# A change to a kernel

A Trainium2 kernel in raw Bass. Each change is traced through the code before it is run; then its result is given, and at the end why.

## The inputs

From the reference program:

~~~python
kernel_name = 'mk_adaln_d1_jaxref_r4_9c84b6'
~~~

The reference program's inputs, by name, type and shape:

~~~text
L0_attn_X: float32 [4, 512, 512]
L0_attn_W_in: float32 [1536, 512]
L0_attn_b_in: float32 [1536]
L0_attn_W_out: float32 [512, 512]
L0_attn_b_out: float32 [512]
L0_ffn_gate_w: float32 [64, 512]
L0_ffn_gu_w: float32 [64, 256, 512]
L0_ffn_dp_w: float32 [64, 512, 128]
L0_ffn_sh_gate_w: float32 [128, 512]
L0_ffn_sh_up_w: float32 [128, 512]
L0_ffn_sh_down_w: float32 [512, 128]
L0_ffn_sh_gate1_w: float32 [1, 512]
L0_c: float32 [4, 512]
L0_wmod: float32 [512, 3072]
~~~

## The kernel

This version passes the check below. Parts that the changes do not touch are left out, as marked.

~~~python
from contextlib import ExitStack
import numpy as np
import concourse.bass as bass
from concourse import mybir
ALU = mybir.AluOpType
ACT = mybir.ActivationFunctionType
F32 = mybir.dt.float32
BF16 = mybir.dt.bfloat16
I32 = mybir.dt.int32
U32 = mybir.dt.uint32
P = 128
BATCH = 4
SEQ = 512
D = 512
KC = D // P
TPB = SEQ // P
TOKENS = BATCH * SEQ
TILES = TOKENS // P
ROT = D // 2
HALF = ROT // 2
EXPERTS = 64
TOPK = 8
INNER = 128
EV = EXPERTS + 1
GU = 2 * INNER
WROW = KC * GU + D
WSLOTS = 7
FIRST_SLOTS = 9
SLOT_COLS = TOKENS // P
PAIRS = TOKENS * TOPK
XW = D + EXPERTS
ROUND = 8
YBUFS = 4
RING = 4
# ... lines 35 to 48 stand in the diff
SLOT_AT = [q * WROW for q in range(FIRST_SLOTS - 1)] + [12 * WROW]
COLD = EXPERTS
COUNT_AT, SPREAD_AT, ROWS_AT, LIST_AT = 1, 2, 3, 4
BODY = []
SINGLE = []
for e in range(1, EXPERTS + 1):
    BODY += [(e, 0), (e, 1)]
    if e in GROUP_AFTER:
        BODY.append((None, len(SINGLE)))
        SINGLE.append(("group", GROUP_AFTER.index(e)))
    if e in REST_AFTER:
        BODY.append((None, len(SINGLE)))
        SINGLE.append(("rest", REST_AFTER.index(e)))
SINGLES = len(SINGLE)
BODY_TILES = len(BODY)
SINGLE_TILE = [t for t in range(BODY_TILES) if BODY[t][0] is None]
GROUP_TILE = [t for t in SINGLE_TILE if SINGLE[BODY[t][1]][0] == "group"]
REST_TILE = [t for t in SINGLE_TILE if SINGLE[BODY[t][1]][0] == "rest"]
UNIT = []
for t in range(BODY_TILES):
    if BODY[t][0] is None:
        UNIT.append((t,))
    elif BODY[t][1] == 0:
        UNIT.append((t, t + 1))
UNITS = len(UNIT)
SINGLE_UNIT = [u for u in range(UNITS) if len(UNIT[u]) == 1]
REST_UNIT = [u for u in SINGLE_UNIT if UNIT[u][0] in REST_TILE]
assert all(b > a + 1 for a, b in zip(SINGLE_UNIT, SINGLE_UNIT[1:])) and SINGLE_UNIT[0] > LIST_AT
assert all(GROUP_AFTER[i] >= GROUP * (i + 1) for i in range(GROUPS)) and len(GROUP_TILE) == GROUPS
def slot_of_expert(e):
    return e - 1 if e <= FIRST_SLOTS else (e - FIRST_SLOTS - 1) % WSLOTS
SLOT_USES = [sum(slot_of_expert(e) == q for e in range(1, EXPERTS + 1)) for q in range(FIRST_SLOTS)]
def use_of_slot(e):
    return sum(slot_of_expert(f) == slot_of_expert(e) for f in range(1, e + 1))
def next_in_slot(e):
# ... lines 84 to 90 stand in the diff
LATE = TOPK - EARLY
CHUNK = 4
CHUNKS = TILES // CHUNK
ECHUNKS = 3
CHUNK_AT = [EARLY_TILES[0] + 1 + 3 * i for i in range(CHUNKS)]
CHUNK_AT += [EARLY_TILES[1] + 1 + 2 * i for i in range(CHUNKS)]
CHUNK_AT += [EARLY_TILES[2] + 1 + 2 * i for i in range(CHUNKS)]
CHUNK_AT += [EARLY_TILES[3] + i for i in range(2 * CHUNKS)]
ADDED = (EARLY - 1) * CHUNKS - ECHUNKS
BACK = 7
NMOD = 6
LN_EPS = 1e-5
NEG = -3.0e38
FAR = 1 << 22
ROOT_GUESS = 1.8348545e-20
C_ID, C_TRI, C_TRIX = 0, P, 2 * P
C_FLAT = C_TRIX + EV
C_RANK = C_FLAT + COLD
C_PICK = C_RANK + REST
C_GROUP = C_PICK + EXPERTS
C_ROW = C_GROUP + GROUPS
C_NUMBER = C_ROW + COLD
C_BASE = C_NUMBER + 1
C_LATEST = C_BASE + 1
CONSTS = C_LATEST + EARLY
PICKS = [(7, 6, 5), (4, 3), (2, 1), (0,)]
# ... lines 117 to 122 stand in the diff
        self.sem, self.start, self.n = sem, start, 0
    def mark(self, ins):
        ins.then_inc(self.sem, 1)
        self.n += 1
        return self.start + self.n
def build(nc, x_in, w_in, b_col, b_row, w_out, b_out, gates, experts, c_t, w_mod, tables, rope_rows,
          rope_cols, out):
    slots = nc.dram_tensor("slot_table", [P * EXPERTS * SLOT_COLS, 1], I32)
    h2_rows = nc.dram_tensor("h2_rows", [TOKENS, XW], F32)
    y_rows = nc.dram_tensor("y_rows", [PAIRS, D], F32)
    h2t_kept = nc.dram_tensor("h2t_kept", [P, KC * SEQ], F32)
    mod_rows = nc.dram_tensor("mod_rows", [BATCH, NMOD * D], F32)
    ctx = ExitStack()
    with ctx:
        def sb(name, shape, dt=F32):
            return ctx.enter_context(nc.sbuf_tensor(name, shape, dt))
        def sem(name):
            return ctx.enter_context(nc.semaphore(name))
        x = sb("x", [P, TILES * D])
        store = sb("store", [P, 13 * WROW])
        wqkv = store[:, 0:KC * 3 * D]
        front = store[:, KC * 3 * D:KC * 3 * D + KC * NMOD * D]
        region = [front[:, i * KC * D:(i + 1) * KC * D] for i in range(NMOD)]
        wmod = [region[i].rearrange("p (k d) -> p k d", k=KC) for i in (0, 3, 4, 1, 2, 5)]
        hT = region[0].rearrange("p (k s) -> p k s", k=KC)
        qT = region[1].rearrange("p (k s) -> p k s", k=KC)
        woa = region[2].rearrange("p (k s) -> p k s", k=KC)
        kv = region[3].rearrange("p (i d) -> p i d", i=TPB)
        kb, vb, rope_t, res_t = (region[4][:, i * D:(i + 1) * D] for i in range(4))
        rope_q = [region[5][:, D:2 * D], region[5][:, 2 * D:3 * D]]
        shared_w = store[:, 12 * WROW:13 * WROW]
        shared_act = sb("shared_act", [P, SEQ])
        shared_inter = sb("shared_inter", [P, SEQ])
        square_junk = shared_act[:, :]
        win = wqkv.rearrange("p (k e) -> p k e", k=KC)
        down_w = [region[5][:, 3 * D:4 * D]]
        wo = sb("wo", [P, KC, D])
        kcos = sb("kcos", [P, TPB, ROT])
        ksin = sb("ksin", [P, TPB, ROT])
        down_w += [r[:, 2 * i:2 * i + 2, :].rearrange("p a c -> p (a c)") for r, i in ((kcos, 0), (kcos, 1), (ksin, 0))]
        qcos = sb("qcos", [P, SEQ])
        qsin = sb("qsin", [P, SEQ])
        bias_kv = sb("bias_kv", [P, 2, D])
        xn = sb("xn", [P, TPB, D])
        h2 = sb("h2", [P, TPB, D])
        h2T = sb("h2T", [P, KC, SEQ])
        rows_a = sb("rows_a", [P, 3, D])
        rows_b = sb("rows_b", [P, 2, D])
        rows_g = sb("rows_g", [P, BATCH, D])
        gate_w = sb("gate_w", [P, KC, EV])
        const = sb("const", [P, CONSTS])
        ident = const[:, C_ID:C_ID + P]
        tri_bf = sb("tri_bf", [P, P], BF16)
        ones_bf = sb("ones_bf", [P, P], BF16)
        ones1 = sb("ones1", [P, 1])
        heads = sb("heads", [P, 1])
        tbl = sb("tbl", [P, DUMMY_COL + 2], I32)
        spare = sb("spare", [P, D])
        pair = sb("pair", [P, TILES, TOPK], I32)
        first_row = sb("first_row", [P, EXPERTS], I32)
        bqc = sb("bqc", [P, KC])
        cT = sb("cT", [P, KC * BATCH])
        silu_c = sb("silu_c", [P, KC * BATCH])
        firstc = sb("firstc", [P, 2 * KC * BATCH])
        secondc = sb("secondc", [P, 2 * KC * BATCH])
        stats = sb("stats", [P, TPB, 6])
        mean_var = sb("mean_var", [P, TILES, 2])
        rstd = sb("rstd", [P, TILES])
        shift = sb("shift", [P, TILES])
        std = sb("std", [P, TILES])
        stats2 = sb("stats2", [P, TPB, 6])
        mean_var2 = sb("mean_var2", [P, TPB, 2])
        rstd2 = sb("rstd2", [P, TPB])
        shift2 = sb("shift2", [P, TPB])
        ksq = sb("ksq", [P, TPB])
        krn = sb("krn", [P, TPB])
        var = sb("var", [P, 3, TPB])
        corr = sb("corr", [P, 3, TPB])
        asum = sb("asum", [P, KC])
        logit = sb("logit", [P, TPB, EV])
# ... lines 203 to 242 left out
        rank_f = sb("rank_f", [P, REST])
        rank_n = sb("rank_n", [P, REST], I32)
        rank_lane = sb("rank_lane", [P, REST], I32)
        rank_col = sb("rank_col", [P, REST], I32)
        base = sb("base", [P, REST])
        base_f = sb("base_f", [P, REST])
        base_n = sb("base_n", [P, REST], I32)
        addr = sb("addr", [P, REST], I32)
# ... lines 251 to 257 left out
        gid_rest = sb("gid_rest", [P, REST], I32)
        gid_group = sb("gid_group", [P, GROUPS], I32)
        sid_group = sb("sid_group", [P, GROUPS], I32)
        sid_rest = sb("sid_rest", [P, REST], I32)
# ... lines 262 to 384 left out
        s_ws = [sem(f"s_ws{q}") for q in range(FIRST_SLOTS)]
# ... lines 386 to 434 left out
        def part_of(m, g):
            kind, i = SINGLE[m]
            if kind == "group":
                return slice(g * QUARTER, (g + 1) * QUARTER), g * QUARTER, fixed_w[slot_of_expert(GROUP * i + 1 + g)]
            return slice(g * HALF_TILE, (g + 1) * HALF_TILE), g * HALF_TILE, rest_w[g]
        def parts_of(m):
            return [part_of(m, g) for g in range(GROUP if SINGLE[m][0] == "group" else 2)]
# ... lines 442 to 457 left out
        def _(sp):
# ... lines 459 to 505 left out
                sp.wait_ge(s_woa, KC * b)
                sp.wait_ge(s_res, TPB * b)
                load_rows_a(b)
            next_rows_a(1)
            for b in range(BATCH):
                if b == KEPT:
                    sp.wait_ge(s_h2T, KC * (KEPT + 1))
                    sp.dma_start(h2t_kept[:, :], h2T[:, :, :].rearrange("p c s -> p (c s)")).then_inc(s_kept, 16)
                if b == LAST:
                    sp.wait_ge(s_q, KC * BATCH)
                    sp.wait_ge(s_kept, 16)
                    sp.dma_start(hT.rearrange("p c s -> p (c s)"), h2t_kept[:, :]).then_inc(s_kept, 16)
                if b + 2 < BATCH:
                    next_rows_a(b + 2)
                sp.wait_ge(s_h2, TPB * (b + 1))
                sp.dma_start(h2_view[b], h2[:, :, :]).then_inc(s_h2w, 16)
                sp.wait_ge(s_wt, b + 1)
                sp.dma_start(w_view[b], wtok[:, :, :]).then_inc(s_ww, 16)
                if b + 1 < BATCH:
                    load_rows_b(b + 1)
            def load_fixed(e):
                q = slot_of_expert(e)
                sp.dma_start(fixed_w[q], experts[e]).then_inc(s_ws[q], 16)
            by_lane = slots[:, :].rearrange("(p c) w -> p (c w)", p=P)
            def load_table(i):
                a, b = PARTS[i]
                sp.dma_start(tbl[:, a * SLOT_COLS:b * SLOT_COLS], by_lane[:, (a - 1) * SLOT_COLS:(b - 1) * SLOT_COLS]).then_inc(s_tbl[min(i, LAST_PARTS[0])], 16)
            def picks_in(i):
                sp.wait_ge(s_scat_last[i], 16 * TPB * len(PICKS[i]))
            load_fixed(1)
            sp.wait_ge(s_scat[0], 16 * TOPK * TPB * 2)
            sp.wait_ge(s_scat[1], 16 * TOPK * TPB)
            picks_in(0)
            load_table(0)
            load_fixed(2)
            sp.wait_ge(s_ws[1], 16)
            load_fixed(3)
            picks_in(1)
            load_table(1)
            load_fixed(4)
            picks_in(2)
            load_table(2)
            sp.wait_ge(s_shg, KEPT + 1)
            load_fixed(5)
            picks_in(3)
            for i in range(3, len(PARTS)):
                load_table(i)
            for g in range(GROUP):
                sp.dma_start(sid_group[g * QUARTER:(g + 1) * QUARTER, :],
                             by_lane[0:QUARTER, :].rearrange("p (i g c) -> p i g c", g=GROUP, c=SLOT_COLS)[:, :, g, FIXED], allow_slow_non_contiguous=True).then_inc(s_cT, 16)
            sp.wait_ge(s_o, TPB * BATCH)
            load_fixed(6)
            sp.wait_ge(s_shd, TILES)
            load_fixed(7)
            load_fixed(8)
            load_fixed(9)
            def load_rest_gu(n):
                for h in HALVES:
                    e = sp.value_load(rest_e[0:1, 2 * n + h:2 * n + h + 1], min_val=0, max_val=EXPERTS)
                    sp.dma_start(rest_w[h][:, 0:KC * GU], experts[bass.ds(e, 1), :, 0:KC * GU].rearrange("o p w -> (o p) w")).then_inc(s_rest_gu, 16)
            def load_rest_down(n):
                for h in HALVES:
                    e = sp.value_load(rest_e[0:1, 2 * n + h:2 * n + h + 1], min_val=0, max_val=EXPERTS)
                    sp.dma_start(rest_w[h][:, KC * GU:WROW], experts[bass.ds(e, 1), :, KC * GU:WROW].rearrange("o p w -> (o p) w")).then_inc(s_rest_down, 16)
            def read_chunk(j):
                k, c = j // CHUNKS, j % CHUNKS
                landed_upto(sp, EARLY_TILES[k])
                if k:
                    n = j - CHUNKS
                    if n >= ECHUNKS:
                        sp.wait_ge(s_added, CHUNK * (n - ECHUNKS + 1))
                    for i in range(CHUNK):
                        sp.dma_start(next_row[CHUNK * (n % ECHUNKS) + i], y_view[CHUNK * c + i, :, TOPK - 1 - k, :]).then_inc(s_next[n % ECHUNKS], 16)
                else:
                    for i in range(CHUNK):
                        sp.dma_start(early[CHUNK * c + i], y_view[CHUNK * c + i, :, TOPK - 1, :]).then_inc(s_first, 16)
            for t in range(BODY_TILES):
                if t in GROUP_TILE:
                    sp.wait_ge(s_d, t + 1)
                    i = GROUP_TILE.index(t)
# ... lines 586 to 592 stand in the diff
                if t in REST_TILE[:-1]:
                    n = REST_TILE.index(t)
                    sp.wait_ge(s_G, REST_UNIT[n] + 1)
                    load_rest_gu(n + 1)
                    sp.wait_ge(s_d, t + 1)
                    load_rest_down(n + 1)
                for j in range(EARLY * CHUNKS):
                    if CHUNK_AT[j] == t:
                        sp.wait_ge(s_d, t + 1)
                        read_chunk(j)
            for j in range(EARLY * CHUNKS):
                if CHUNK_AT[j] >= BODY_TILES:
                    read_chunk(j)
            used = laps_used(sp)
            landed_upto(sp, BODY_TILES)
            with sp.If(used > 0):
                with sp.Fori(0, COLD) as r:
                    with sp.If(r < used):
                        sp.wait_ge(c_done, r + 1)
                        apart(sp)
                        e = sp.value_load(plan[1][:, bass.ds(r, 1)], min_val=1, max_val=EXPERTS)
                        sp.dma_start(fixed_w[0], experts[bass.ds(e, 1)].rearrange("o p w -> (o p) w")).then_inc(s_ws[0], 16)
                sp.wait_ge(c_done, used + 1)
                apart(sp)
                for k in range(EARLY):
                    if k:
                        sp.wait_ge(s_added, CHUNK * ADDED + TILES * k)
                    for g in range(TILES):
                        sp.dma_start(again[g], y_view[g, :, TOPK - 1 - k, :]).then_inc(s_first, 16)
                sp.wait_ge(s_added, CHUNK * ADDED + TILES * EARLY)
            def read_back(g):
                sp.dma_start(back[g % BACK], y_view[g, :, 0:LATE, :]).then_inc(s_fl[g % BACK], 16)
            for q in range(FIRST_SLOTS):
                sp.wait_ge(s_ws[q], 16 * SLOT_USES[q])
            for g in range(BACK):
                read_back(g)
            for g in range(TILES):
                if g + BACK < TILES:
                    sp.wait_ge(s_ft, g + 1)
                    read_back(g + BACK)
                sp.wait_ge(s_fo, g + 1)
                sp.dma_start(out_view[:, g:g + 1, :], x_tiles[:, g:g + 1, :]).then_inc(s_out, 16)
            sp.wait_ge(s_out, 16 * TILES)
        @block.gpsimd
        def _(pool):
            pool.iota(tbl[:, :], pattern=[[0, DUMMY_COL + 2]], base=PAIRS, channel_multiplier=0).then_inc(s_fill, 1)
            pool.iota(pair[:, :, :], pattern=[[P * TOPK, TILES], [1, TOPK]], base=0, channel_multiplier=TOPK).then_inc(s_fill, 1)
            pool.iota(first_row[:, :], pattern=[[TOKENS, EXPERTS]], base=0, channel_multiplier=0).then_inc(s_fill, 1)
            pool.iota(sid_rest[:, :], pattern=[[0, REST]], base=PAIRS, channel_multiplier=0).then_inc(s_fill, 1)
            def put_pair(b, i, k, done):
                pool.indirect_dma_start(
                    out=slots[:, :], out_offset=bass.IndirectOffsetOnAxis(ap=place[b % 2][:, i, k:k + 1], axis=0),
                    in_=pair[:, b * TPB + i, k:k + 1], in_offset=None).then_inc(done, 16)
            def scatter(b, first, last):
                pool.wait_ge(s_place, b + 1)
                for n in range(first, last):
                    put_pair(b, n // TOPK, n % TOPK, s_scat[b % 2])
            def scatter_picks(i, tiles):
                for k in PICKS[i]:
                    for n in tiles:
                        put_pair(LAST, n, k, s_scat_last[i])
            def landed(b, n):
                pool.wait_ge(s_scat[b % 2], 16 * (TOPK * TPB * (b // 2) + n))
            pool.wait_ge(s_rows_a, 48)
            for i in range(TPB):
                pool.wait_ge(s_xn, i + 1)
                if i:
                    pool.wait_ge(s_res, i)
                pool.tensor_tensor(res_t, rows_a[:, 1, :], xn[:, i, :], ALU.mult).then_inc(s_first_res, 1)
                pool.tensor_tensor(x_at(i), x_at(i), rows_a[:, 2, :], ALU.add).then_inc(s_first_res, 1)
                pool.wait_ge(s_first_res, 2 * i + 2)
                pool.tensor_tensor(x_at(i), x_at(i), res_t, ALU.add).then_inc(s_res, 1)
            pool.wait_ge(s_prefill, 16)
            pool.wait_ge(s_fill, 4)
            for b in range(BATCH - 1):
                for n in range(0, TOPK * TPB, TOPK):
                    scatter(b, n, n + TOPK)
                    landed(b, n + TOPK)
            pool.wait_ge(s_place, LAST + 1)
            scatter_picks(0, range(HT))
# ... lines 673 to 733 left out
            for t in range(BODY_TILES):
                if t == ID_AT:
# ... lines 736 to 740 left out
                if ID_AT <= t < ID_AT + REST:
                    take_ids(t - ID_AT)
# ... lines 743 to 774 left out
        def _(sc):
# ... lines 776 to 897 left out
            def take_x(u):
                for i, n in enumerate(UNIT[u]):
# ... lines 900 to 912 left out
            def weights_of(u):
                if u in SINGLE_UNIT:
                    return
                for t in UNIT[u]:
# ... lines 917 to 922 left out
            for u in range(UNITS):
                if u + 1 < UNITS:
# ... lines 925 to 928 left out
            with sc.If(used > 0):
                with sc.Fori(0, COLD) as r:
                    with sc.If(r < used):
# ... lines 932 to 940 left out
                        sc.wait_ge(s_G, r + UNITS + 1)
# ... lines 942 to 945 left out
        def _(ve):
# ... lines 947 to 1243 left out
            def list_group():
                ve.wait_ge(s_cT, 16 + 16 * GROUP)
                ve.tensor_scalar(gid_group[:, :], sid_group[:, :], TOPK.bit_length() - 1, None,
                                 ALU.logical_shift_right).then_inc(s_gid, 1)
            def list_rest():
                ve.wait_ge(s_scat_last[-1], 16 * TPB * len(PICKS[-1]) + 16 * REST)
# ... lines 1250 to 1353 left out
            def take_rows():
                t0.mark(ve.scalar_tensor_tensor(out=rank_f[:, :], in0=plan_bank[:, 0:REST], scalar=-float(HALF_TILE),
                                                in1=const[:, C_RANK:C_RANK + REST], op0=ALU.mult, op1=ALU.add))
                t0.mark(ve.tensor_copy(base[:, :], plan_bank[:, 24:24 + REST]))
                t0.mark(ve.tensor_scalar(base_f[:, :], plan_bank[:, 24:24 + REST], 0.0, float(FAR), ALU.is_equal, ALU.mult))
# ... lines 1359 to 1377 left out
                step(t0, ve.tensor_scalar(list_f[0], list_f[0], float(DUMMY_COL), None, ALU.min))
                ve.tensor_copy(plan[0], list_f[0]).then_inc(s_plan, 1)
                ve.tensor_copy(plan[1], list_f[1]).then_inc(s_plan, 1)
                ve.wait_ge(s_plan, 3)
            def gated(u):
                ve.wait_ge(s_sl, u + 1)
                if u >= RING:
                    ve.wait_ge(s_d, UNIT[u - RING][-1] + 1)
                if u == COUNT_AT:
                    take_counts()
                if u == SPREAD_AT:
                    take_start()
                if u == ROWS_AT:
                    take_rows()
                if u == LIST_AT:
                    take_listed()
                if u in SINGLE_UNIT:
                    ve.tensor_tensor(inter[u % RING][:, 0:INNER], rest_bank[:, INNER:GU], act[u % 2][:, 0:INNER], ALU.mult).then_inc(s_in, 1)
                else:
                    ve.tensor_tensor(inter[u % RING], pair_bank[u % 2][:, PAIR:2 * PAIR], act[u % 2], ALU.mult).then_inc(s_in, 1)
                if u == COUNT_AT:
                    count_halves()
                if u == SPREAD_AT:
                    place_halves()
                if u == ROWS_AT:
                    addresses()
                if u == LIST_AT:
                    plan_listed()
            def weight_picked(u):
                t = UNIT[u][0]
                s, n = t % ROUND, BODY[t][1]
                ve.wait_ge(s_xg[s], 16 * (t // ROUND + 1))
                if n:
                    ve.wait_ge(s_picked, n)
                kind, i = SINGLE[n]
                of = const[:, C_GROUP + i:C_GROUP + i + 1] if kind == "group" else base[:, i:i + 1]
                ve.scalar_tensor_tensor(out=picked[:, :], in0=const[:, C_PICK:C_PICK + EXPERTS], scalar=of,
                                        in1=xg[s][:, D:XW], op0=ALU.is_equal, op1=ALU.mult,
                                        accum_out=wgt[:, s:s + 1]).then_inc(s_picked, 1)
            def take_y(t):
                ve.wait_ge(s_d, t + 1)
                if BODY[t][0] is None:
                    ve.wait_ge(s_picked, BODY[t][1] + 1)
                else:
                    ve.wait_ge(s_wgt, fixed_upto(t + 1))
                if t >= YBUFS:
                    ve.wait_ge(s_sc[t % YBUFS], 16 * (t // YBUFS))
                ve.tensor_scalar(yb[t % YBUFS], bank[4 + t % 2][:, :], wgt[:, t % ROUND:t % ROUND + 1], None, ALU.mult).then_inc(s_y, 1)
            def take_inter(u):
                ve.wait_ge(s_I, SINGLE_UNIT.index(u) + 1)
                ve.tensor_copy(inter[u % RING][:, P:2 * P], rest_bank[:, GU:GU + P]).then_inc(s_iT, 1)
            def taken(u):
                for b in [u - 2] * (u - 2 in SINGLE_UNIT) + [u - 1] * (1 <= u <= UNITS and u - 1 not in SINGLE_UNIT):
                    for n in UNIT[b]:
                        take_y(n)
            def add_next(m):
                n, g = m // CHUNK, m % TILES
                if m % CHUNK == 0:
                    ve.wait_ge(s_next[n % ECHUNKS], 16 * CHUNK * (n // ECHUNKS + 1))
                if m == 0:
                    ve.wait_ge(s_first, 16 * TILES)
                if m >= TILES:
                    ve.wait_ge(s_added, m - TILES + 1)
                ve.tensor_tensor(early[g], early[g], next_row[m % (CHUNK * ECHUNKS)], ALU.add).then_inc(s_added, 1)
            ADD_AT = [CHUNK_AT[CHUNKS + m // CHUNK] + SOON + m % CHUNK // 2 for m in range(CHUNK * ADDED)]
            def lists(t):
                if t == 6:
                    list_fixed(2)
                if t == 10:
                    list_fixed(3)
                    list_group()
                if t == 12:
                    for i in LAST_PARTS:
                        list_fixed(i)
            added = 0
            for u in range(UNITS):
                for t in UNIT[u]:
                    lists(t)
                if u - 1 in SINGLE_UNIT:
                    take_inter(u - 1)
# ... lines 1458 to 1464 stand in the diff
                    add_next(added)
                    added += 1
            take_inter(UNITS - 1)
            taken(UNITS)
            taken(UNITS + 1)
            while added < CHUNK * ADDED:
                add_next(added)
                added += 1
            used = laps_used(ve)
            with ve.If(used > 0):
                with ve.Fori(0, COLD) as r:
                    with ve.If(r < used):
                        ve.wait_ge(c_done, r + 1)
                        apart(ve)
                        col = ve.value_load(plan[0][:, bass.ds(r, 1)], min_val=0, max_val=DUMMY_COL)
                        for j in range(FIXED):
                            ve.tensor_scalar(gid_cold[:, j:j + 1], tbl[:, bass.ds(col + j, 1)], TOPK.bit_length() - 1, None,
                                             ALU.logical_shift_right).then_inc(s_lists, 1)
                            ve.tensor_copy(sid_cold[:, j:j + 1], tbl[:, bass.ds(col + j, 1)]).then_inc(s_lists, 1)
                        ve.wait_ge(s_sl, r + UNITS + 1)
                        apart(ve)
                        ve.tensor_tensor(inter[0], pair_bank[0][:, PAIR:2 * PAIR], act[0], ALU.mult).then_inc(s_in, 1)
                        for j in range(FIXED):
                            ve.wait_ge(s_d, FIXED * r + BODY_TILES + j + 1)
                            apart(ve)
                            ve.wait_ge(s_wgt, FIXED * r + FIXED * EXPERTS + j + 1)
                            apart(ve)
                            ve.tensor_scalar(yb[j], bank[4 + j][:, :], wgt[:, j:j + 1], None, ALU.mult).then_inc(s_y, 1)
                ve.wait_ge(s_added, CHUNK * ADDED)
                for n in range(ECHUNKS):
                    ve.wait_ge(s_next[n], 16 * CHUNK * (((EARLY - 1) * CHUNKS + ECHUNKS - 1 - n) // ECHUNKS))
                for k in range(EARLY):
                    ve.wait_ge(s_first, 16 * TILES * (k + 2))
                    if k:
                        ve.wait_ge(s_added, CHUNK * ADDED + TILES * k)
                    for g in range(TILES):
                        if k == 0:
                            ve.tensor_copy(early[g], again[g]).then_inc(s_added, 1)
                        elif k < EARLY - 1 or g < TILES - CHUNK * ECHUNKS:
                            ve.tensor_tensor(early[g], early[g], again[g], ALU.add).then_inc(s_added, 1)
                        else:
                            ve.tensor_copy(next_row[(k * TILES - TILES + g) % (CHUNK * ECHUNKS)], again[g]).then_inc(s_added, 1)
                ve.wait_ge(s_added, CHUNK * ADDED + TILES * EARLY)
                ve.nop(nofuse=True)
            ve.wait_ge(s_added, CHUNK * ADDED)
            paired = {}
            def add_last(g):
                m = (EARLY - 2) * TILES + g
                n = m // CHUNK
                ve.wait_ge(s_next[n % ECHUNKS], 16 * CHUNK * (n // ECHUNKS + 1))
                paired[g] = t0.mark(ve.tensor_tensor(early[g], early[g], next_row[m % (CHUNK * ECHUNKS)], ALU.add))
            for g in range(TILES):
                if g in paired:
                    ve.wait_ge(s_v, paired[g])
                ve.wait_ge(s_ft, g + 1)
                step(t0, ve.tensor_tensor(early[g], early[g], sum_bank[g % BACK][:, :], ALU.add))
                step(t0, ve.tensor_tensor(early[g], early[g], rows_g[:, g // TPB, :], ALU.mult))
                ve.tensor_tensor(x_at(g), x_at(g), early[g], ALU.add).then_inc(s_fo, 1)
                if TILES - CHUNK * ECHUNKS <= g + 3 < TILES:
                    add_last(g + 3)
        @block.tensor
        def _(pe):
            pe.wait_ge(s_silu, 1)
            def modulate(m, chunks=range(KC)):
                for k in chunks:
                    if m == 0:
                        pe.wait_ge(s_wmod_part[k], 16)
                    elif k == 0:
                        pe.wait_ge(s_wmod[m], 16)
                    mm = pe.matmul(mod_bank[m], silu_c[:, k * BATCH:(k + 1) * BATCH], wmod[m][:, k, :],
                                   start=(k == 0), stop=(k == KC - 1), tile_position=(0, QUAD if m == 1 else 0))
                if k == KC - 1:
                    mm.then_inc(s_mod, 1)
            def modulate_side_by_side(ms):
                for m in ms:
                    pe.wait_ge(s_wmod[m], 16)
                for k in range(KC):
                    for m in ms:
                        q = (NMOD - 1 - m) * QUAD
                        mm = pe.matmul(mod_bank[m], silu_c[:, k * BATCH:(k + 1) * BATCH], wmod[m][:, k, :],
# ... lines 1545 to 1781 left out
            def turn(u):
                for t in UNIT[u]:
# ... lines 1784 to 1789 left out
            def gate_up(u, w):
                if u >= 2:
                    pe.wait_ge(s_in, u - 1)
                pe.wait_ge(s_xT, UNIT[u][-1] + 1)
# ... lines 1794 to 1799 left out
            def gate_up_single(u):
# ... lines 1801 to 1805 left out
                pe.wait_ge(s_xT, UNIT[u][0] + 1)
# ... lines 1807 to 1811 left out
            def down(u, w):
                pe.wait_ge(s_in, u + 1)
                for i, t in enumerate(UNIT[u]):
# ... lines 1815 to 1818 left out
            def down_single(u):
                t, m = UNIT[u][0], SINGLE_UNIT.index(u)
# ... lines 1821 to 1831 left out
            def plan_step(u):
# ... lines 1833 to 1838 left out
                if u == ROWS_AT:
                    pe.wait_ge(s_past, 2)
                    of_half = inside.rearrange("p (n h) -> p h n", h=2)
                    for h in HALVES:
                        rows = slice(h * HALF_TILE, (h + 1) * HALF_TILE)
                        pe.matmul(plan_bank[rows, 0:REST], start[:, 0:1].to_broadcast([EV, HALF_TILE]), of_half[:, h, :],
                                  start=True, stop=True, tile_position=(0, h * HALF_TILE))
                        pe.matmul(plan_bank[rows, 24:24 + REST], const[0:EV, C_BASE:C_BASE + 1].to_broadcast([EV, HALF_TILE]),
# ... lines 1847 to 1855 left out
            def slot_of(u):
                return fixed_w[slot_of_expert(BODY[UNIT[u][0]][0])]
            def downs(u):
                if u - 2 in SINGLE_UNIT:
                    down_single(u - 2)
                if 1 <= u <= UNITS and u - 1 not in SINGLE_UNIT:
# ... lines 1862 to 1864 left out
            for u in range(UNITS):
                if u + 1 < UNITS:
# ... lines 1867 to 1874 left out
                else:
                    e = BODY[UNIT[u][0]][0]
# ... lines 1877 to 1881 left out
            turn_inter(UNITS - 1)
            downs(UNITS)
            downs(UNITS + 1)
            used = laps_used(pe)
            with pe.If(used > 0):
                with pe.Fori(0, COLD) as r:
                    with pe.If(r < used):
# ... lines 1889 to 1906 left out
                        pe.wait_ge(s_in, r + UNITS + 1)
# ... lines 1908 to 1923 left out
def _constants():
# ... lines 1925 to 1930 left out
    c[:, C_RANK:C_RANK + REST] = (QUARTER + lane % HALF_TILE + HALF_TILE * (lane // HALF_TILE))[:, None] + P * np.arange(REST)[None, :]
    c[:, C_PICK:C_PICK + EXPERTS] = np.arange(EXPERTS) * SLOT_COLS + FIXED
    c[:, C_GROUP:C_GROUP + GROUPS] = (GROUP * np.arange(GROUPS)[None, :] + lane[:, None] // QUARTER) * SLOT_COLS + FIXED
# ... lines 1934 to 1936 left out
    c[:, C_LATEST:C_LATEST + EARLY] = [e * TOKENS for e in EARLY_UPTO[::-1]]
# ... lines 1938 to 1979 left out
~~~

## The check

Each version is built for the chip and then run in the instruction-level simulator with its race detector on. The run must end, and the outputs must be finite and agree with the reference within bounds. A version can fail by a data race, a semaphore race, a deadlock, NaN or inf, wrong values, a read of memory that it has not written, or a refusal by the build. The simulator fills memory that was never written with NaN and refuses most reads of bytes that still belong to an earlier tile. The race detector takes semaphore waits and drains, with what follows from them, as order. Queue order serves between TensorE's matmuls and transposes, except in the row-tile case below; on another engine it does not order a compute instruction's write after an earlier compute instruction's read, whatever the distance. It also counts as data races, when nothing orders them, two engines on one PSUM bank and 32-partition quadrant, reads included; two matmuls from different row tiles of one tiling mode into one bank and quadrant; and two Pool instructions in which different Q7 cores both read or both write the same 16 partitions, the cores being counted from each operand's start partition. A wait on an engine's compute instruction covers its earlier compute instructions. Most reads of SBUF or PSUM bytes last written under another tensor's name are refused, padding included.

## Change 1, to the kernel above

~~~diff
--- before.py
+++ after.py
@@ -35,14 +35,14 @@
 PAIR = 2 * 128
 STORE_BACK = 2
 FIXED = 2
-GROUP = 4
+GROUP = 2
 QUARTER = P // GROUP
 GROUPS = EXPERTS // GROUP
 HALF_TILE = P // 2
 HALVES = range(2)
 CAP = FIXED * P + QUARTER
-GROUP_AFTER = [7, 9] + [GROUP * (i + 1) for i in range(2, GROUPS)]
-REST_AFTER = [18, 22, 26, 30, 34, 38, 42]
+GROUP_AFTER = [7 + i if i < 6 else GROUP * (i + 1) for i in range(GROUPS)]
+REST_AFTER = [17, 25, 33]
 REST = len(REST_AFTER)
 PLACES = 2 * REST
 MOST = 2
@@ -84,7 +84,7 @@
     return min([f for f in range(e + 1, EXPERTS + 1) if slot_of_expert(f) == slot_of_expert(e)], default=None)
 DUMMY_COL = EV * SLOT_COLS
 SOON = 5
-EARLY_UPTO = [44, 52, 56, 60, 60]
+EARLY_UPTO = [42, 50, 56, 58, 60]
 EARLY = len(EARLY_UPTO)
 EARLY_TILES = [GROUP_TILE[e // GROUP - 1] + 1 for e in EARLY_UPTO]
 assert all(e % GROUP == 0 for e in EARLY_UPTO) and REST_TILE[-1] < EARLY_TILES[0]
@@ -117,6 +117,7 @@
 PARTS = [(1, 4), (4, 6), (6, 8), (8, 12), (12, 38), (38, EXPERTS + 1)]
 LAST_PARTS = (4, 5)
 ID_AT = 14
+IDS_UNIT = next(u for u in range(UNITS) if UNIT[u][0] >= ID_AT + REST + 5)
 PART_OF_EXPERT = {e: i for i, (a, b) in enumerate(PARTS) for e in range(a, b)}
 class Tally:
     def __init__(self, sem, start=0):
@@ -586,7 +587,7 @@
                     for e in range(GROUP * i + 1, GROUP * (i + 1) + 1):
                         if next_in_slot(e):
                             load_fixed(next_in_slot(e))
-                    if i == FIRST_SLOTS // GROUP:
+                    if i == (FIRST_SLOTS - 1) // GROUP:
                         sp.wait_ge(s_addr, 2)
                         load_rest_gu(0)
                         load_rest_down(0)
@@ -1458,7 +1459,7 @@
                 if u in SINGLE_UNIT:
                     weight_picked(u)
                 gated(u)
-                if UNIT[u][0] == ID_AT + REST + 5:
+                if u == IDS_UNIT:
                     list_rest()
                 taken(u)
                 while added < CHUNK * ADDED and ADD_AT[added] <= UNIT[u][-1]:
~~~

### Trace

**Step 1. The hunks.**
- Hunk 1: GROUP 4→2, so QUARTER = 64, GROUPS = 32, CAP = 320. GROUP_AFTER = [7,8,9,10,11,12,14,16,…,64]. REST_AFTER = [17,25,33], so REST = 3 and PLACES = 6. This touches `sid_group`, `gid_group`, the rank buffers, `const` columns, unit numbering and `s_cT` counts.
- Hunk 2: EARLY_UPTO = [42,50,56,58,60], which moves CHUNK_AT, ADD_AT and C_LATEST.
- Hunk 3: new name IDS_UNIT.
- Hunk 4: the group index at which SP first loads `rest_w`.
- Hunk 5: `list_rest()` runs at `u == IDS_UNIT`.

**Step 2. Do the build-time asserts hold?** `GROUP_AFTER[i] >= GROUP * (i + 1)`: 7≥2, 8≥4, …, 12≥12, then equality. Tiles: experts 1–7 take 0–13, group 0 is 14, expert 8 is 15–16, group 1 is 17, expert 9 is 18–19, group 2 is 20, then singles 23, 26, 29, 34, 39, rest 42, group 45. Single units start at 7, 9, 11, 13; `b > a + 1` holds with a gap of exactly 2, and 7 > LIST_AT. All EARLY_UPTO are even, and the last rest tile follows expert 33, before EARLY_TILES[0] = 108. No assert refuses.

**Step 3. Are the group shapes and constants consistent?** `by_lane` has 1024 columns; `(i g c)` with g=2, c=16 gives i=32, so each of two DMAs writes `[64, 32]` into `sid_group`, partitions 0–63 and 64–127. All 128 are written. VE waits `16 + 16 * GROUP` = 48, matching the two added increments. C_GROUP uses `lane // QUARTER` = 0 or 1, matching `GROUP * i + 1 + g`. `part_of` gives 64-partition slices at 0 and 64, the same geometry as the rest branch, so the column positions are legal.

**Step 4. Do the rest ranks meet the end of the group part?** C_RANK starts at QUARTER = 64 in column FIXED. The group takes lanes 0–63 of that column. The first half covers 64–127; a second half covers 128–191, the next column's lanes 0–63. There is neither a gap nor a double. `plan_bank[:, 0:3]` and `24:27` stay in the old columns, and CAP moves with QUARTER. Growth is 12 columns in `const` and 16 in each of two int32 tiles, under 200 bytes before the rest buffers shrink; the total cannot be formed from the printed lines.

**Step 5. Can weight loads deadlock?** Expert 10 needs slot 0, freed by group 0 (experts 1,2), tile 14. PE runs `down_single(7)` in `downs(9)`; expert 10 is unit 12. Expert 12 (unit 16) needs group 1, finished in `downs(11)`. Expert 16 (unit 22) needs group 3, tile 23, finished in `downs(15)`. Expert 17 needs expert 10, group 4, tile 26. Expert 64 needs expert 57, group 28, tile 147. All loads precede their need.

**Step 6. Rest weights.** `(FIRST_SLOTS - 1) // GROUP` = 4, group 4 = experts 9,10, after tile 26. Experts 8 (group 3) and 9 are then finished, so the single-use slots 7 and 8 are idle. The definition of `rest_w` is left out. The old formula would now also give 4, so this hunk alters nothing at GROUP = 2. The rest tile itself is 42.

**Step 7. IDS_UNIT.** ID_AT + REST + 5 = 22 is the second tile of expert 10 (21,22); equality would never match. The new search finds tile 23, unit 13. `list_rest` waits `16*TPB*len(PICKS[-1]) + 16*REST`; Pool issues the REST part at t=14–16. By then VE has issued `take_y` through tile 19, from `taken(11)`. Pool's own waits there are left out, but its printed position is seven tiles behind. The first rest tile, 42, comes far later. No cycle is seen.

**Step 8. Does the narrower gap of 2 break pipelining?** Before, singles were at least 3 units apart. At u=9, `downs(9)` does `down_single(7)` (tile 14), then `down(8)` (15, 16); at u=10 nothing; at u=11 tiles 17, 18, 19. Tile order holds, and `taken(u)` has the same condition. PE puts tile 16 in bank 4 after VE reads 14; VE reaches that read once `gated(9)` has its own inputs, which do not depend on tile 16.

`pair_bank[0]` for u=10 waits `s_in` ≥ 9, which covers unit 8.

`wgt`: `weight_picked(11)` writes column 20%8 = 4 after VE read it for tile 12. Queue order would not suffice. But `take_y(16)`, already issued in `taken(9)`, waits `s_sc[0]` for tile 12's scatter, whose data came from that completed read. For u=9, `take_y(13)` similarly covers tile 9. The cover is there.

**Step 9. `rest_bank` at gap 2.** `take_inter(7)` on VE reads columns 256–383 at u=8. `gate_up_single(9)` writes the bank at PE u=9. If it comes ahead of `downs(9)`, as the left-out loop lines would decide, the `s_iT` dependency of `down_single(7)` would come too late to serve it. The Trainium skill's PSUM page says two engines on one bank and quadrant must be kept apart. The lines of `gate_up_single` that would hold its wait are left out, so this is neither closed nor shown broken. The printed assert `b > a + 1` names gap 2 as the supported minimum.

**Step 10. Early reads.** EARLY_TILES = 108, 128, 143, 148, 153. CHUNK_AT = 109,112,115,118; 129,131,133,135; 144,146,148,150; 148…155. Chunk 11 (t=150) now comes after chunks 12 and 13 (t=148, 149). Does that break the ring?

Chunk 12 is n=8, buffer 2, waits `s_added` 24. Chunk 13 is n=9, buffer 0, waits 28, meaning n≤6 was added; chunk 10 (n=6) was issued at 148, added at VE tiles 153–154. Chunk 11 is n=7, buffer 1, waits 20. Chunk 14 (n=10, buffer 1) waits 32 and follows chunk 11 within t=150, since j ascends. Each `s_next` sees its own n in order: 6,9; 7,10; 8,11. VE adds n=7 at tiles 155–156, after chunk 11 was allowed out. No cycle or mixed increment results.

**Step 11. The last reads.** Chunk 16 at t=152 waits for tiles through 152 to land. VE adds it at tiles 157–158, after `take_y(152)` in the unit of 155. Chunk 19 (n=15) waits 52 = CHUNK × ADDED, reachable because n=12 is chunk 16. All CHUNK_AT are below 163. In the body SP has no later weight load to hold up.

**Step 12. Values.** Overflow beyond 320 rows and three rest tiles falls to the printed `used > 0` path, whose counts follow UNITS, BODY_TILES and ADDED. C_LATEST follows EARLY_UPTO. The detection lines are left out.

**Step 13. Weighing.** No printed line fails. The riskiest printed access is the rewrite of `wgt` at gap 2, closed by `ve.wait_ge(s_sc[t % YBUFS], 16 * (t // YBUFS))`. The main remaining doubt is the unseen `rest_bank` wait, a data race if absent; an early-read fallback comes next. The forecast is a pass.

Verdict before the run: it passes the check (chance of passing: 70 in 100).

### Result

The version passed the check. It also gave the right result on a Trainium2 chip.

## Why change 1 passed

A near version deadlocked:

~~~text
DeadlockException: Deadlock detected!
simulate(): machine quiescent with 6 timeline(s) still parked — deadlock:
  The program has branches, so an instruction said to be still to come may never run.
  Core 0: PL is stuck at I-1768 (EventSemaphore, just before kernel.py:692): s_gid (Sem207) is 1 and must be >= 2. Everything found on this core that adds to it has run; DVE I-6456 (TensorScalarPtr, kernel.py:1246) is the last in program order.
[cut]
~~~

From that version to this one:

~~~diff
--- before.py
+++ after.py
@@ -118,4 +118,5 @@
 LAST_PARTS = (4, 5)
 ID_AT = 14
+IDS_UNIT = next(u for u in range(UNITS) if UNIT[u][0] >= ID_AT + REST + 5)
 PART_OF_EXPERT = {e: i for i, (a, b) in enumerate(PARTS) for e in range(a, b)}
 class Tally:
@@ -1459,5 +1460,5 @@
                     weight_picked(u)
                 gated(u)
-                if UNIT[u][0] == ID_AT + REST + 5:
+                if u == IDS_UNIT:
                     list_rest()
                 taken(u)
~~~

The easiest place to break is the build-time test that emits `list_rest()`. With REST = 3, `ID_AT + REST + 5` is 22. The new GROUP_AFTER puts expert 10 on tiles 21 and 22, so no unit has `UNIT[u][0]` equal to 22. The near version's `if UNIT[u][0] == ID_AT + REST + 5:` is therefore false for every u, and the list is never emitted.

Its message fits: Pool stands at an `s_gid` wait of 2, with `s_gid` at 1. The last instruction adding to it, DVE I-6456, a TensorScalarPtr, is the one in `list_group()`, line 1246 by the line marks, whose printed statement ends `.then_inc(s_gid, 1)`. The second increment must come from `list_rest()`, whose remaining lines are left out: the two versions differ only in whether it is emitted, and the run ends once it is.

`IDS_UNIT = next(u for u in range(UNITS) if UNIT[u][0] >= ID_AT + REST + 5)` gives unit 13, first tile 23, and `u == IDS_UNIT` matches exactly once. The REST part of its own wait is likely met by Pool's `take_ids` at tiles 14 to 16, the last seven tiles earlier, with the first rest tile at 42.

The starting kernel had the same equality. There 14 + 7 + 5 = 26, which is the tile of group 2 and so a unit start; that coincidence protected it. The rule comes from the code and the message: a wait needs an emitted increment.

The trace in hindsight. Step 7 decided it: "equality would never match" is right, since 22 is the second tile of expert 10, and unit 13 with tile 23 is right too. It did not name `s_gid`, the wait that would have hung.



Step 9 stayed open on the left-out wait of `gate_up_single`; the pass shows no race there in the simulator, though which line orders it remains unprinted. Step 6 left the definition of `rest_w` open, and step 12 the detection lines; the pass is consistent with both, but whether the `used > 0` path ran is not shown. Step 7 also relied on Pool's unseen waits, which the run shows do not close a cycle.

To carry over. When a change renumbers tiles or units, evaluate every build-time equality that emits an instruction with the new numbers, and check that it still matches once, because another engine may wait on the increment it emits.
